# A change to a kernel

A Trainium2 kernel in raw Bass. Each change is traced through the code before it is run; then its result is given, and at the end why.

## The inputs

The reference program's inputs, by name, type and shape:

~~~text
x: float32 [64, 64, 256]
ctx_512: float32 [64, 64, 64]
L0_xattn_q_norm_w: float32 [256]
L0_xattn_k_norm_w: float32 [64]
L0_xattn_w_out: float32 [256, 256]
L0_ffn_input_ids: int32 [4, 128]
L0_ffn_gate_w: float32 [16, 256]
L0_ffn_gate_b: float32 [16]
L0_ffn_W1: float32 [16, 176, 256]
L0_ffn_W3: float32 [16, 176, 256]
L0_ffn_W2: float32 [16, 256, 176]
L0_ffn_Ws1: float32 [176, 256]
L0_ffn_Ws3: float32 [176, 256]
L0_ffn_Ws2: float32 [256, 176]
~~~

## The kernel

This version passes the check below. Parts that the changes do not touch are left out, as marked.

~~~python
import concourse.bass as bass
from concourse import mybir
from contextlib import ExitStack
RC = {"desc": 0, "tri": 16, "ia": 144, "ib": 160, "rev": 168, "tile": 200, "pos": 232, "blk": 240, "sel": 248}
def xattn_moe_kernel(
    nc: bass.Bass,
    x: bass.AP,
    ctx: bass.AP,
    qk_norm: bass.AP,
    w_out: bass.AP,
    gate_w: bass.AP,
    gate_b: bass.AP,
# ... lines 13 to 21 left out
):
# ... lines 23 to 25 left out
    AX = mybir.AxisListType
    P = 128
    TOK, D = x.shape
    TILES = TOK // P
    S = 64
    G, NH, NL, HD = 4, 2, 2, 16
    KV = G * HD
    E = gate_b.shape[-1]
    CAP = 128
    I2 = w13.shape[-1]
    I = I2 // 2
    IA, IB = 112, I - 112
    LN_EPS = 1e-5
    RMS_EPS = 1e-5
    FAR = 8192.0
    BLOCKS = TOK // 512
    WARM = (9, 3, 4)
    LATE = 3
    WRING = 4
    with ExitStack() as ctx_all:
        def keep(stack, name, shape, dt):
            return stack.enter_context(nc.sbuf_tensor(name, shape, dt))
        def sem(name):
            return ctx_all.enter_context(nc.semaphore(name))
        z_rows = nc.dram_tensor("z_rows", [TOK, D], f32).ap()
        X = keep(ctx_all, "X", [P, TILES, D], f32)
        ZT = keep(ctx_all, "ZT", [P, 2, TOK], f32)
        ident = keep(ctx_all, "ident", [P, P], f32)
        GW = keep(ctx_all, "GW", [P, 2, 32], f32)
        WS13 = keep(ctx_all, "WS13", [P, 2, I2], f32)
        WS2 = keep(ctx_all, "WS2", [P, 2, D], f32)
        rc = keep(ctx_all, "rc", [P, const_route.shape[1]], f32)
# ... lines 58 to 62 left out
        KH = keep(at, "KH", [P, 2, 2, P], f32)
# ... lines 64 to 71 left out
        WO = keep(at, "WO", [P, NL, D], f32)
# ... lines 73 to 81 left out
        QA = keep(at, "QA", [P, 2, NH, 2, P], bf16)
        KA = keep(at, "KA", [P, 2, 2, G * S], bf16)
        MX = keep(at, "MX", [P, 2, 16], bf16)
        MM = keep(at, "MM", [80, 2, P], bf16)
        PT = keep(at, "PT", [P, 2, NH, 2, 2, P], f32)
        VBD = keep(at, "VBD", [P, 2, 2, 2, 2, HD], f32)
        logsum = keep(at, "logsum", [P, 2 * P], f32)
        rsum = keep(at, "rsum", [P, 2 * P], f32)
        OT = keep(at, "OT", [P, 2, NL, 2, S], f32)
        Z = keep(at, "Z", [P, 2, D], f32)
        at.close()
        ff = ctx_all.enter_context(ExitStack())
        GA = keep(ff, "GA", [P, 2, 2, 512], f32)
        UA = keep(ff, "UA", [P, 2, 2, 512], f32)
        H = keep(ff, "H", [P, 2, 2, 512], f32)
        DS = keep(ff, "DS", [P, 2, 512], f32)
        OUTB = keep(ff, "OUTB", [P, 2, 2, 512], f32)
        LS = keep(ff, "LS", [P, 2, 512], f32)
        W13 = keep(ff, "W13", [P, WRING, 2, I2], f32)
        W2 = keep(ff, "W2", [P, WRING, 2, D], f32)
        XG = keep(ff, "XG", [P, WRING, D], f32)
        GB = keep(ff, "GB", [P, E], f32)
        RW = [keep(ff, f"RW{i}", [P, TILES * E], f32) for i in range(7)]
        RS = [keep(ff, f"RS{i}", [P, TILES], f32) for i in range(4)]
        MB = keep(ff, "MB", [P, TILES * E], bf16)
        trib = keep(ff, "trib", [P, P], bf16)
        onesb = keep(ff, "onesb", [P, P], bf16)
        cnt = keep(ff, "cnt", [P, E], f32)
        slot_i = keep(ff, "slot_i", [P, TILES * E], i32)
        ab_i = keep(ff, "ab_i", [P, 2, TILES * E], i32)
        HT = TILES // 4
# ... lines 113 to 119 stand in the diff
        hib = keep(ff, "hib", [P, TILES * E], bf16)
        lob = keep(ff, "lob", [P, TILES * E], bf16)
        wv = [keep(ff, f"wv{i}", [P, TILES * E], bf16) for i in range(4)]
        dg = keep(ff, "dg", [P, 2, NV * 8, 8], f32)
        dv = keep(ff, "dv", [P, 2, NV, 8], f32)
        dr = keep(ff, "dr", [P, 4, 8], f32)
        lay = keep(ff, "lay", [P, 4, 8, 16], f32)
        idx = keep(ff, "idx", [P, E], i32)
        wslot = keep(ff, "wslot", [P, E], f32)
        XE = keep(ff, "XE", [P, 2, 2, P], f32)
        SE = keep(ff, "SE", [P, 2, 2, P], f32)
        HE = keep(ff, "HE", [P, 2, 2, P], f32)
        YE = keep(ff, "YE", [P, WRING, D], f32)
        PS = ctx_all.enter_context(nc.psum_tensor("PS", [P, 8, 512], f32))
        B = [PS[:, i, :] for i in range(8)]
        plain_ps, swap_ps, max_ps, sc_ps, pv_ps, mix_ps = B[0], B[1], (B[2], B[3]), (B[4], B[5]), B[6], B[7]
        mixb = mix_ps[:, 256:320].bitcast(bf16)
        x_in = [sem(f"x_in{i}") for i in range(4)]
        ident_in, rope_in, attc_in, wout_in, ws_in, rc_in = (sem(n) for n in ("ident_in", "rope_in", "attc_in", "wout_in", "ws_in", "rc_in"))
        v_in = [sem(f"v_in{i}") for i in range(2)]
        zero_done, setup_pool = sem("zero_done"), sem("setup_pool")
        const_b, tables, warm_in = sem("const_b"), sem("tables"), sem("warm_in")
        stats_done, aggr_done, var_done = sem("stats_done"), sem("aggr_done"), sem("var_done")
        veps_done = sem("veps_done")
        rstd_done, xhat_done, khat_done = sem("rstd_done"), sem("xhat_done"), sem("khat_done")
        shift_done, swap_done = sem("shift_done"), sem("swap_done")
        qk_transposed, roped, qkt_done = sem("qk_transposed"), sem("roped"), sem("qkt_done")
        kbd_done = [sem(f"kbd_done{b}") for b in range(2)]
        ka_done, qa_done, max_scored, max_done = sem("ka_done"), sem("qa_done"), sem("max_scored"), sem("max_done")
        max_transposed, mm_done, scored, probs_done = sem("max_transposed"), sem("mm_done"), sem("scored"), sem("probs_done")
        pv_done, log_done, rsum_done, ot_done = sem("pv_done"), sem("log_done"), sem("rsum_done"), sem("ot_done")
        projected, x1_done, z_stats, z_aggr, z_var = sem("projected"), sem("x1_done"), sem("z_stats"), sem("z_aggr"), sem("z_var")
        z_done, z_transposed, zt_done = sem("z_done"), sem("z_transposed"), sem("zt_done")
        z_stored = [sem(f"z_stored{i}") for i in range(2)]
        def after(eng, s, n):
            if not isinstance(n, int) or n > 0:
                eng.wait_ge(s, n)
        FIRST, LOOP0, LOOP1, LAST = -2, 8, 30, TILES + 7
        DRAIN = TILES + 1
        X_CHUNKS = [(0, 1), (1, 4), (4, 8), (8, TILES)]
        def pipeline(eng, body):
            for t in range(FIRST, LOOP0):
                body(t, t % 2, t // 2)
            with eng.Fori(0, (LOOP1 - LOOP0) // 2) as i:
                for p in range(2):
                    body(i * 2 + (LOOP0 + p), p, i + LOOP0 // 2)
            for t in range(LOOP1, LAST):
                body(t, t % 2, t // 2)
        def active(t, lag):
            return not isinstance(t, int) or 0 <= t - lag < TILES
        def x_loaded(eng, t, lag):
            if isinstance(t, int):
# ... lines 172 to 177 stand in the diff
            after(eng, ka_done, u - 1)
            eng.tensor_tensor(KBD[:, q, b, :].rearrange("p (g k) -> p g k", g=G),
                              QKT[:, q, NL, b * S:(b + 1) * S].unsqueeze(1).to_broadcast([P, G, S]),
                              ropec[:, 2 * P:2 * P + G].unsqueeze(2).to_broadcast([P, G, S]), ALU.mult).then_inc(kbd_done[b], 1)
        xe_ps, ge_ps, ye_bank = (B[6], B[7]), (B[5], B[0]), (B[1], B[2])
        block = ctx_all.enter_context(nc.Block())
        lg_done, ls_done, lt_done, l_done = sem("lg_done"), sem("ls_done"), sem("lt_done"), sem("l_done")
        rt = sem("rt")
        exp_done, ln_done, sqrt_done = sem("exp_done"), sem("ln_done"), sem("sqrt_done")
        mask_done, prefix_done, cnt_done = sem("mask_done"), sem("prefix_done"), sem("cnt_done")
        hot_done, dispatched, lay_done, listed, lists_done = (
            sem("hot_done"), sem("dispatched"), sem("lay_done"), sem("listed"), sem("lists_done"))
# ... lines 190 to 195 stand in the diff
        xg_in = [sem(f"xg_in{i}") for i in range(WRING)]
        xe_t, xe_done, ge_done, se_done, he_done, ye_ps, ye_done = (
            sem("xe_t"), sem("xe_done"), sem("ge_done"), sem("se_done"), sem("he_done"), sem("ye_ps"), sem("ye_done"))
        added = sem("added")
        ctx_v = ctx.rearrange("(n k) (gp g2 d) -> n k gp g2 d", k=S, gp=2, g2=2)
        @block.sync
        def _(sp):
            x_v = x.rearrange("(n p) c -> p n c", p=P)
            c_v = ctx.rearrange("(n p) c -> p n c", p=P)
            def load_x(c):
                lo, hi = X_CHUNKS[c]
                sp.dma_start(C[:, lo:hi, :], c_v[:, lo:hi, :]).then_inc(x_in[c], 16)
                sp.dma_start(X[:, lo:hi, :], x_v[:, lo:hi, :]).then_inc(x_in[c], 16)
            load_x(0)
            sp.dma_start(ident[:, :], const_rope[:, 0:P]).then_inc(ident_in, 16)
            load_x(1)
            sp.dma_start(ropec[:, :], const_rope[:, P:3 * P + G]).then_inc(rope_in, 16)
            sp.dma_start(qkn[:, :, :], qk_norm).then_inc(rope_in, 16)
            sp.dma_start(attc[:, :], const_attn).then_inc(attc_in, 16)
            sp.dma_start(pickf[:, :], const_pick).then_inc(attc_in, 16)
            load_x(2)
            sp.dma_start(WO[:, :, :], w_out).then_inc(wout_in, 16)
            load_x(3)
            sp.dma_start(rc[:, :], const_route).then_inc(rc_in, 16)
            sp.dma_start(WS13[:, :, :], ws13).then_inc(ws_in, 16)
            sp.dma_start(WS2[0:IA, 0, :], ws2[0:IA, :]).then_inc(ws_in, 16)
            sp.dma_start(WS2[0:IB, 1, :], ws2[IA:I, :]).then_inc(ws_in, 16)
            sp.dma_start(GW[:, :, 0:E], gate_w).then_inc(ws_in, 16)
            def body(t, p, i2):
                if active(t, 2):
                    u, q = t - 2, p
                    if isinstance(t, int) and t == 2:
                        sp.wait_ge(zero_done, 1)
                    after(sp, pv_done, u - 1)
                    for g2 in range(2):
                        for b in range(2):
                            sp.dma_start(VBD[g2 * S:(g2 + 1) * S, q, b, :, g2, :],
                                         ctx_v[u * 2 + b, :, :, g2, :]).then_inc(v_in[q], 16)
                if active(t, 6):
                    u, q = t - 6, p
                    sp.wait_ge(z_done, u + 1)
                    sp.dma_start(z_rows[bass.ds(u * P, P), :] if not isinstance(u, int) else z_rows[u * P:(u + 1) * P, :],
                                 Z[:, q, :]).then_inc(z_stored[q], 16)
            pipeline(sp, body)
            sp.wait_ge(zt_done, TILES)
            sp.wait_ge(z_stored[0], 16 * (TILES // 2))
            sp.wait_ge(z_stored[1], 16 * (TILES // 2))
            sp.dma_start(GB[:, :], gate_b.to_broadcast([P, E])).then_inc(rc_in, 16)
            def load_w(e, r):
                sp.dma_start(W13[:, r, :, :], w13[e, :, :, :]).then_inc(w_in[r], 16)
                sp.dma_start(W2[0:IA, r, 0, :], w2[e, 0:IA, :]).then_inc(w_in[r], 16)
                sp.dma_start(W2[0:IB, r, 1, :], w2[e, IA:I, :]).then_inc(w_in[r], 16)
# ... lines 248 to 250 left out
            def store_res(n, k, slot, stored):
                sp.dma_start(out_v[n * 2 + k, :, :, :], OUTB[:, slot, k, :].rearrange("p (j c) -> p j c", j=2)).then_inc(stored, 16)
# ... lines 253 to 265 left out
        def _(pool):
# ... lines 267 to 271 left out
            def body(t, p, i2):
# ... lines 273 to 282 left out
                lo = 0 if active(t, -2) else 2
# ... lines 284 to 301 left out
            def block_h(m, q):
                pool.wait_ge(silu_done, m * 4 + 4)
                after(pool, dn_done, m - 1)
                pool.tensor_tensor(H[0:IA, q, 0, :], GA[0:IA, q, 0, :], UA[0:IA, q, 0, :], ALU.mult).then_inc(h_done, 1)
                pool.tensor_tensor(H[0:IB, q, 1, :], GA[0:IB, q, 1, :], UA[0:IB, q, 1, :], ALU.mult).then_inc(h_done, 1)
            def block_res(m, first):
                for k in range(2):
                    pool.wait_ge(dn_copied, m * 2 + (k + 1))
                    if not first:
                        pool.wait_ge(res_stored[k], m * 16)
                    pool.tensor_tensor(OUTB[:, 0, k, :].rearrange("p (j c) -> p j c", j=2),
                                       DS[:, k, :].rearrange("p (j c) -> p j c", j=2),
                                       X[:, bass.ds(m * 4 + 2 * k, 2), :] if not isinstance(m, int) else X[:, m * 4 + 2 * k:m * 4 + 2 * k + 2, :],
                                       ALU.add).then_inc(res_done, 1)
            def body_and_ffn(t, p, i2):
                body(t, p, i2)
                if isinstance(t, int) and t == DRAIN + 4:
                    pool.wait_ge(scored, TILES)
                    block_h(0, 0)
            pipeline(pool, body_and_ffn)
# ... lines 322 to 331 stand in the diff
                pool.indirect_dma_start(out=XG[:, e % WRING, :], out_offset=None, in_=z_rows,
                                        in_offset=bass.IndirectOffsetOnAxis(ap=idx[:, e:e + 1], axis=0)).then_inc(xg_in[e % WRING], 16)
            block_h(BLOCKS - 2, 0)
            pool.wait_ge(lists_done, 2)
            pool.wait_ge(z_stored[0], 16 * (TILES // 2))
# ... lines 337 to 343 stand in the diff
            for n in range(LATE):
                pool.wait_ge(late_stored[n], 32)
            for e in range(E):
                if e and WRING + e < E:
                    gather(WRING + e)
                pool.wait_ge(ye_done, e + 1)
                if e:
                    pool.wait_ge(added, 16 * e)
                pool.indirect_dma_start(out=out, out_offset=bass.IndirectOffsetOnAxis(ap=idx[:, e:e + 1], axis=0),
                                        in_=YE[:, e % WRING, :], in_offset=None, compute_op=ALU.add).then_inc(added, 16)
            pool.wait_ge(added, 16 * E)
        @block.scalar
        def _(act):
# ... lines 357 to 425 left out
            def block_silu(m, q, bank=0):
                act.wait_ge(gu_done, m * 3 + 3)
                after(act, h_done, (m - 1) * 2)
                act.activation(GA[0:IA, q, 0, :], B[bank][0:IA, :], ACT.Silu).then_inc(silu_done, 1)
                act.activation(UA[0:IA, q, 0, :], B[bank + 1][0:IA, :], ACT.Copy).then_inc(silu_done, 1)
                act.activation(GA[0:IB, q, 1, :], B[bank + 2][0:IB, :], ACT.Silu).then_inc(silu_done, 1)
                act.activation(UA[0:IB, q, 1, :], B[bank + 2][IB:2 * IB, :], ACT.Copy).then_inc(silu_done, 1)
            def block_dn(m):
                act.wait_ge(dn_done, m + 1)
                after(act, res_done, m * 2)
                for k in range(2):
                    act.activation(DS[:, k, :], B[3 + k][:, :], ACT.Copy).then_inc(dn_copied, 1)
            def body_and_ffn(t, p, i2):
# ... lines 439 to 441 left out
                elif isinstance(t, int) and t == DRAIN + 3:
                    act.wait_ge(roped, TILES * 2)
                    block_silu(0, 0)
            pipeline(act, body_and_ffn)
            block_silu(1, 1, 3)
            act.wait_ge(rt, 1)
            act.activation(RW[2][:, :], RW[1][:, :], ACT.Exp).then_inc(exp_done, 1)
# ... lines 449 to 460 stand in the diff
                for r in range(WRING):
                    q = r % 2
                    act.wait_ge(ge_done, n * WRING + (r + 1))
                    act.activation(SE[0:IA, q, 0, :], ge_ps[q][0:IA, 0:P], ACT.Silu).then_inc(se_done, 1)
                    act.activation(SE[0:IB, q, 1, :], ge_ps[q][0:IB, 2 * P:3 * P], ACT.Silu).then_inc(se_done, 1)
        @block.tensor
        def _(pe):
# ... lines 468 to 474 left out
            def body(t, p, i2):
                if active(t, 0):
# ... lines 477 to 482 left out
                    for v, bank in ((0, plain_ps), (1, swap_ps)):
                        for nl in range(NL):
                            pe.transpose(bank[:, nl * P:(nl + 1) * P], XH[:, q, v, nl * P:(nl + 1) * P], ident[:, :])
                        last = pe.transpose(bank[:, 2 * P:3 * P], KH[:, q, v, :], ident[:, :])
                    last.then_inc(qk_transposed, 1)
                def score(nh):
                    u, q = t - 2, p
                    rows = slice(nh * S, (nh + 1) * S)
                    for b in range(2):
                        for gp in range(2):
                            col = (b * 2 + gp) * P
                            pe.matmul(sc_ps[nh][:, col:col + P], KBD[rows, q, b, gp * P:(gp + 1) * P],
                                      QKT[rows, q, 0:NL, b * S:(b + 1) * S], start=(b == 0 and gp == 0), stop=False,
                                      skip_group_check=True)
# ... lines 497 to 501 left out
                if active(t, 7):
                    u, q = t - 7, (p + 1) % 2
                    pe.wait_ge(z_done, u + 1)
                    for c in range(2):
                        last = pe.transpose(mix_ps[:, c * P:(c + 1) * P], Z[:, q, c * P:(c + 1) * P], ident[:, :])
# ... lines 507 to 513 left out
                if active(t, 2):
                    score(1)
                    pe.wait_ge(mm_done, t - 1)
                    for nh in range(NH):
                        for b in range(2):
                            for gp in range(2):
                                col = (b * 2 + gp) * P
                                last = pe.matmul(sc_ps[nh][:, col:col + P], pick[:, (nh * 2 + b) * 2 + gp, :], MM[:, p, :],
                                                 start=False, stop=True, skip_group_check=True)
                    last.then_inc(scored, 1)
                if active(t, 1):
# ... lines 525 to 531 left out
                    for nh in range(NH):
                        for b in range(2):
                            last = pe.matmul(max_ps[nh][:, b * 256:(b + 1) * 256], QA[:, q, nh, b, :], KA[:, q, b, :],
                                             start=True, stop=True)
                    last.then_inc(max_scored, 1)
                if active(t, 3):
# ... lines 538 to 544 left out
                    for nh in range(NH):
                        for gp in range(2):
                            r0 = 32 * (2 * nh + gp)
                            for b in range(2):
# ... lines 549 to 551 left out
                                last = pe.matmul(pv_ps[r0:r0 + 32, (2 + b) * P:(3 + b) * P], attc[:, 512:544], probs,
                                                 start=True, stop=True)
                    last.then_inc(pv_done, 1)
                if active(t, 4):
# ... lines 556 to 565 left out
                    for nl in range(NL):
                        last = pe.matmul(mix_ps[:, 0:D], OT[:, q, nl, :, :].rearrange("p a b -> p (a b)"), WO[:, nl, :],
                                         start=(nl == 0), stop=(nl == NL - 1))
                    last.then_inc(projected, 1)
            GU = ((0, IA), (IA, 2 * IA), (2 * IA, I2))
            def gu_part(m, k, bank):
                cols = slice(m * 512, (m + 1) * 512)
                lo, hi = GU[k]
                for c in range(2):
                    last = pe.matmul(B[bank][0:hi - lo, :], WS13[:, c, lo:hi], ZT[:, c, cols], start=(c == 0), stop=(c == 1))
# ... lines 576 to 592 left out
            for k in range(2):
                for c in range(2):
                    for j in range(4):
                        n = k * 4 + j
                        last = pe.matmul(B[6 + k][32 * j:32 * j + 32, :], GW[:, c, :], ZT[:, c, n * 512:(n + 1) * 512],
                                         start=(c == 0), stop=(c == 1), skip_group_check=True)
                last.then_inc(lg_done, 1)
            pe.wait_ge(silu_done, 4)
            for k in range(2):
                pe.wait_ge(ls_done, k + 1)
                for c in range(4):
                    last = pe.transpose(B[k][:, c * P:(c + 1) * P], LS[:, k, c * P:(c + 1) * P], ident[:, :])
                last.then_inc(lt_done, 1)
            def block_gu(m):
                pe.wait_ge(silu_done, 4 if m == 2 else m * 4)
# ... lines 608 to 614 stand in the diff
                    after(pe, dn_copied, m * 2)
                for j in range(4):
                    o = B[3 + j // 2][:, (j % 2) * D:(j % 2 + 1) * D]
                    pe.matmul(o, H[0:IA, q, 0, j * P:(j + 1) * P], WS2[0:IA, 0, :], start=True, stop=False)
# ... lines 619 to 633 stand in the diff
                                         OBV[:, c % 2, i * 2 + h, :, :].rearrange("p v b -> p (v b)"),
                                         start=(c == 0 and i == 0), stop=(c == 3 and i == HT - 1), skip_group_check=True)
                last.then_inc(dispatched, 1)
            def lists():
                pe.wait_ge(lay_done, 1)
                for hv in range(4):
                    h, v = hv // 2, hv % 2
                    last = pe.matmul(B[6][:, v * E + h * 8:v * E + h * 8 + 8], lay[:, hv, :, :].rearrange("p b a -> p (b a)"),
                                     rc[:, RC["blk"]:RC["blk"] + 8], start=True, stop=True)
                last.then_inc(listed, 1)
            pe.wait_ge(silu_done, 8)
# ... lines 645 to 663 left out
            def expert_t(n, r):
# ... lines 665 to 668 left out
                for c in range(2):
                    last = pe.transpose(xe_ps[q][:, c * P:(c + 1) * P], XG[:, r, c * P:(c + 1) * P], ident[:, :])
                last.then_inc(xe_t, 1)
            def expert_gu(n, r):
# ... lines 673 to 677 left out
                for k, (lo, hi) in enumerate(((0, IA), (IA, 2 * IA), (2 * IA, I2))):
                    for c in range(2):
                        last = pe.matmul(ge_ps[q][0:hi - lo, k * P:(k + 1) * P], W13[:, r, c, lo:hi], XE[:, q, c, :],
# ... lines 681 to 713 left out
        def _(dve):
# ... lines 715 to 717 left out
            def rope_tables():
                dve.wait_ge(rope_in, 32)
                for v in range(2):
                    for nl in range(NL):
                        dve.tensor_scalar(ropet[:, v, nl, :], ropec[:, v * P:(v + 1) * P], qkn[:, v, nl:nl + 1], HD ** -0.5, ALU.mult, ALU.mult).then_inc(tables, 1)
                    dve.tensor_scalar(ropet[:, v, NL, :], ropec[:, v * P:(v + 1) * P], qkn[:, v, NL:NL + 1], None, ALU.mult).then_inc(tables, 1)
                dve.wait_ge(tables, 7)
            def body(t, p, i2):
# ... lines 726 to 760 left out
                if active(t, -2):
                    dve.wait_ge(aggr_done, (t + 3) * 2)
                    after(dve, shift_done, t + 1)
                    dve.tensor_scalar(veps[:, q:q + 1], mv[:, q, 1, 1:2], RMS_EPS, None, ALU.add).then_inc(veps_done, 1)
                    dve.tensor_scalar(var_in[:, q, 0:1], mv[:, q, 0, 1:2], 1.0 + RMS_EPS, LN_EPS * RMS_EPS, ALU.mult, ALU.add).then_inc(var_done, 1)
                    dve.tensor_scalar(negmean[:, q, 0:1], mv[:, q, 0, 0:1], -1.0, None, ALU.mult).then_inc(var_done, 1)
                if active(t, 6):
                    dve.wait_ge(z_aggr, t - 5)
                    after(dve, shift_done, t + 1)
                    dve.tensor_scalar(var_in[:, q, 2:3], mv[:, q, 2, 1:2], LN_EPS, None, ALU.add).then_inc(z_var, 1)
                    dve.tensor_scalar(negmean[:, q, 2:3], mv[:, q, 2, 0:1], -1.0, None, ALU.mult).then_inc(z_var, 1)
                if active(t, -2):
                    dve.wait_ge(veps_done, t + 3)
                    dve.scalar_tensor_tensor(out=var_in[:, q, 1:2], in0=mv[:, q, 1, 0:1], scalar=mv[:, q, 1, 0:1],
                                             in1=veps[:, q:q + 1], op0=ALU.mult, op1=ALU.add).then_inc(var_done, 1)
                if active(t, 5):
                    if not rolled:
                        dve.wait_ge(x1_done, t - 4)
                    dve.bn_stats(stats[:, q, 2, :], X[:, t - 5, :]).then_inc(z_stats, 1)
                if isinstance(t, int) and t == -2:
                    rope_tables()
                if active(t, 0):
                    u, q = t, p
                    dve.wait_ge(qk_transposed, u + 1)
                    after(dve, qkt_done, u)
                    for v, bank in ((0, plain_ps), (1, swap_ps)):
                        dve.tensor_tensor(rp[:, v, :], bank[:, 0:3 * P], ropet[:, v, :, :].rearrange("p a b -> p (a b)"), ALU.mult).then_inc(roped, 1)
                if active(t, -1):
                    u, q = t + 1, (p + 1) % 2
                    dve.wait_ge(rstd_done, u + 1)
                    cv = C[:, u, :].unsqueeze(1).to_broadcast([P, 2, KV])
                    dve.tensor_scalar(KH[:, q, 0, :].rearrange("p (a c) -> p a c", a=2), cv, rstd[:, p, 1:2], None, ALU.mult).then_inc(khat_done, 1)
                    cs = C[:, u, :].rearrange("p (g h d) -> p g h d", h=2, d=8)
                    ks = KH[:, q, 1, :].rearrange("p (a g h d) -> p a g h d", a=2, h=2, d=8)
                    for h in range(2):
                        dve.tensor_scalar(ks[:, :, :, 1 - h, :], cs[:, :, h, :].unsqueeze(1).to_broadcast([P, 2, G, 8]),
                                          rstd[:, p, 1:2], None, ALU.mult).then_inc(khat_done, 1)
                if active(t, 1):
                    u, q = t - 1, (p + 1) % 2
                    dve.wait_ge(max_scored, u + 1)
                    after(dve, max_transposed, u - 1)
                    dve.tensor_reduce(MX[:, q, :], PS[:, 2:4, :].rearrange("p n (a k) -> p (n a) k", k=S), AX.X, ALU.max).then_inc(max_done, 1)
            pipeline(dve, body)
            N = TILES * E
            step = [0]
            def link(ins):
                step[0] += 1
                ins.then_inc(rt, 1)
                dve.wait_ge(rt, step[0])
            def rcc(name, n):
                return rc[:, RC[name]:RC[name] + n]
            def te(ap):
                return ap.rearrange("p (n e) -> p n e", e=E)
            def per_tile(ap):
# ... lines 815 to 820 stand in the diff
            L = RW[0]
            for k in range(2):
                dve.wait_ge(lt_done, k + 1)
                dve.tensor_copy(L[:, k * 256:(k + 1) * 256].rearrange("p (j c e) -> p j c e", j=4, c=4),
                                B[k][:, :].rearrange("p (c j e) -> p j c e", c=4, j=4)[:, :, :, 0:E]).then_inc(l_done, 1)
# ... lines 826 to 831 stand in the diff
            for c in (-1.0 / 4, 1.0 / 3, -1.0 / 2, 1.0):
                link(dve.scalar_tensor_tensor(out=sr[:, :], in0=sr[:, :], scalar=c, in1=ex[:, :], op0=ALU.add, op1=ALU.mult))
            dve.wait_ge(ln_done, 1)
            link(dve.tensor_tensor(sr[:, :], sr[:, :], lg[:, :], ALU.subtract))
# ... lines 836 to 842 stand in the diff
            for n, hot in enumerate((hot1, hot2)):
                if n:
                    link(dve.scalar_tensor_tensor(out=key[:, :], in0=hot1[:, :], scalar=-3e38, in1=key[:, :], op0=ALU.mult, op1=ALU.add))
                link(dve.tensor_reduce(RS[0][:, :], te(key[:, :]), AX.X, ALU.max))
                link(dve.tensor_tensor(te(hot[:, :]), te(key[:, :]), per_tile(RS[0][:, :]), ALU.is_equal))
                link(dve.tensor_tensor(te(hot[:, :]), te(hot[:, :]), per_expert(rcc("desc", E)), ALU.mult))
                link(dve.tensor_reduce(RS[0][:, :], te(hot[:, :]), AX.X, ALU.max))
                link(dve.tensor_tensor(te(hot[:, :]), te(hot[:, :]), per_tile(RS[0][:, :]), ALU.is_equal))
# ... lines 851 to 880 stand in the diff
            link(dve.tensor_scalar(ab_i[:, 0, :], slot_i[:, :], 3, None, ALU.logical_shift_right))
# ... lines 882 to 902 stand in the diff
                                        rcc("blk", 8).unsqueeze(1).to_broadcast([P, NV * 8, 8]), ALU.mult)
            link(ins)
            link(dve.tensor_reduce(dv[:, :, :, :].rearrange("p h v b -> p (h v b)"), dg[:, :, :, :].rearrange("p h v e -> p (h v) e"), AX.X, ALU.add))
            drv = dr[:, :, :].rearrange("p (h v) b -> p h v b", v=2)
            dve.scalar_tensor_tensor(out=drv[:, :, 0, :], in0=dv[:, :, 3, :], scalar=float(P), in1=dv[:, :, 4, :], op0=ALU.mult, op1=ALU.add)
            link(dve.tensor_tensor(drv[:, :, 1, :], dv[:, :, 1, :], dv[:, :, 2, :], ALU.add))
            link(dve.tensor_tensor(drv[:, :, 1, :], drv[:, :, 1, :], dv[:, :, 0, :], ALU.add))
            dve.tensor_tensor(lay[:, :, :, :].rearrange("p v b a -> p (v b) a"),
                              dr[:, :, :].rearrange("p v b -> p (v b)").unsqueeze(2).to_broadcast([P, 32, 16]),
                              rcc("sel", 16).unsqueeze(1).to_broadcast([P, 32, 16]), ALU.mult).then_inc(lay_done, 1)
            dve.wait_ge(listed, 1)
            dve.tensor_copy(idx[:, :], B[6][:, 0:E]).then_inc(lists_done, 1)
            dve.tensor_copy(wslot[:, :], B[6][:, E:2 * E]).then_inc(lists_done, 1)
# ... lines 916 to 933 left out
            def he(e, r):
# ... lines 935 to 938 left out
                dve.tensor_tensor(HE[0:IB, q, 1, :], ge_ps[q][IB:2 * IB, 2 * P:3 * P], SE[0:IB, q, 1, :], ALU.mult).then_inc(he_done, 1)
            def ye(e, r):
# ... lines 941 to 943 left out
                dve.tensor_scalar(YE[:, r, :], ye_bank[q][:, 0:D], wslot[:, bass.ds(e, 1)] if not isinstance(e, int) else wslot[:, e:e + 1], None, ALU.mult).then_inc(ye_done, 1)
            def experts(n, first=False, last=False):
                for r in range(WRING):
                    e = n * WRING + r
                    if not (last and r == WRING - 1):
                        xe(e + 1, (r + 1) % WRING)
                    if first and r == 0:
                        ye(0, 0)
                    else:
                        he(e, r)
# ... lines 954 to 959 stand in the diff
            late_res(2)
            experts(0, first=True)
            with dve.Fori(1, E // WRING - 1) as n:
                experts(n)
            experts(E // WRING - 1, last=True)
            ye(E - 1, WRING - 1)
_INS = ["x", "ctx", "qk_norm", "w_out", "gate_w", "gate_b", "w13", "w2", "ws13", "ws2",
        "const_rope", "const_attn", "const_pick", "const_route"]
def _constants(np):
    p = np.arange(128)
    pos = np.arange(64)
# ... lines 971 to 985 left out
        for g2 in range(2):
# ... lines 987 to 1038 left out
~~~

## The check

Each version is built for the chip and then run in the instruction-level simulator with its race detector on. The run must end, and the outputs must be finite and agree with the reference within bounds. A version can fail by a data race, a semaphore race, a deadlock, NaN or inf, wrong values, a read of memory that it has not written, or a refusal by the build. The simulator fills memory that was never written with NaN and refuses most reads of bytes that still belong to an earlier tile. The race detector takes semaphore waits and drains, with what follows from them, as order. Queue order serves between TensorE's matmuls and transposes, except in the row-tile case below; on another engine it does not order a compute instruction's write after an earlier compute instruction's read, whatever the distance. It also counts as data races, when nothing orders them, two engines on one PSUM bank and 32-partition quadrant, reads included; two matmuls from different row tiles of one tiling mode into one bank and quadrant; and two Pool instructions in which different Q7 cores both read or both write the same 16 partitions, the cores being counted from each operand's start partition. A wait on an engine's compute instruction covers its earlier compute instructions. Most reads of SBUF or PSUM bytes last written under another tensor's name are refused, padding included.

## Change 1, to the kernel above

~~~diff
--- before.py
+++ after.py
@@ -113,7 +113,7 @@
         HN = HT * 2
         NV = 5
         OA = keep(ff, "OA", [P, 2, HN, 16, 8], bf16)
-        OBE = keep(ff, "OBE", [P, HN, 8, 8], bf16)
+        OBE = [LS[:, i, :].bitcast(bf16).rearrange("p (n b e) -> p n b e", b=8, e=8) for i in range(2)]
         OBV = keep(ff, "OBV", [P, 2, HN, NV, 64], bf16)
         iat = keep(ff, "iat", [P, 16, 8], bf16)
         ibt = keep(ff, "ibt", [P, 8, 8], bf16)
@@ -172,6 +172,8 @@
                 for c, (lo, _) in enumerate(X_CHUNKS):
                     if t - lag == lo:
                         eng.wait_ge(x_in[c], 32)
+        def quarter(t, c, n):
+            return t[:, c * HN * 8:(c + 1) * HN * 8].rearrange("p (n e) -> p n e", e=8).unsqueeze(2).to_broadcast([P, HN, n, 8])
         def key_blocks(eng, u, q, b):
             eng.wait_ge(qkt_done, u + 1)
             after(eng, scored, u - 1)
@@ -190,6 +192,9 @@
         gu_done, silu_done, h_done, dn_done, dn_copied, res_done, late_res_done = (
             sem("gu_done"), sem("silu_done"), sem("h_done"), sem("dn_done"), sem("dn_copied"), sem("res_done"),
             sem("late_res_done"))
+        late_h_done = sem("late_h_done")
+        weighed, part_copied, rest_done = sem("weighed"), sem("part_copied"), sem("rest_done")
+        coded, tiles_hot, pos_hot = sem("coded"), sem("tiles_hot"), sem("pos_hot")
         res_stored = [sem(f"res_stored{i}") for i in range(2)]
         late_stored = [sem(f"late_stored{i}") for i in range(LATE)]
         w_in = [sem(f"w_in{i}") for i in range(WRING)]
@@ -322,10 +327,29 @@
             pool.wait_ge(zt_done, TILES)
             block_h(1, 1)
             block_res(0, True)
-            with pool.Fori(0, BLOCKS // 2 - 2) as n:
-                for k in range(2):
-                    block_h(n * 2 + (2 + k), k)
-                    block_res(n * 2 + (1 + k), False)
+            def tile_codes(c):
+                pool.wait_ge(coded, c + 1)
+                if c >= 2:
+                    pool.wait_ge(dispatched, c - 1)
+                pool.tensor_tensor(OBV[:, c % 2, :, 3, :].rearrange("p n (b e) -> p n b e", e=8), OBE[c % 2],
+                                   quarter(wv[3], c, 8), ALU.mult).then_inc(tiles_hot, 1)
+            def weight_rest(k):
+                pool.wait_ge(part_copied, k + 1)
+                pool.tensor_tensor(RW[3][:, :], (RW[3] if k else RW[5])[:, :], wv[k][:, :], ALU.subtract).then_inc(rest_done, 1)
+            block_h(2, 0)
+            block_res(1, False)
+            block_h(3, 1)
+            weight_rest(0)
+            weight_rest(1)
+            block_res(2, False)
+            block_h(4, 0)
+            block_res(3, False)
+            tile_codes(0)
+            block_h(5, 1)
+            tile_codes(1)
+            block_res(4, False)
+            tile_codes(2)
+            tile_codes(3)
             def gather(e):
                 if e >= WRING:
                     pool.wait_ge(xe_t, e - WRING + 1)
@@ -337,7 +361,6 @@
             pool.wait_ge(z_stored[1], 16 * (TILES // 2))
             for e in range(WRING):
                 gather(e)
-            block_h(BLOCKS - 1, 1)
             gather(WRING)
             for k in range(2):
                 pool.wait_ge(res_stored[k], 16 * (BLOCKS - LATE))
@@ -449,12 +472,35 @@
             act.wait_ge(exp_done, 1)
             act.activation(RW[3][:, :], RW[2][:, :], ACT.Ln, bias=1.0).then_inc(ln_done, 1)
             block_dn(0)
-            act.wait_ge(rt, 10)
+            act.wait_ge(rt, 11)
             act.activation(RW[5][:, :], RW[1][:, :], ACT.Sqrt).then_inc(sqrt_done, 1)
-            with act.Fori(0, BLOCKS // 2 - 2) as n:
-                for k in range(2):
-                    block_silu(n * 2 + (2 + k), k)
-                    block_dn(n * 2 + (1 + k))
+            def pos_codes(c):
+                act.wait_ge(coded, c + 1)
+                if c >= 2:
+                    act.wait_ge(dispatched, c - 1)
+                act.activation(OBV[:, c % 2, :, 4, :], OBE[c % 2].rearrange("p n b e -> p n (b e)"), ACT.Identity,
+                               bias=0.0, scale=rc[:, RC["pos"]:RC["pos"] + 1]).then_inc(pos_hot, 1)
+            def weight_part(k):
+                if k:
+                    act.wait_ge(rest_done, k)
+                else:
+                    act.wait_ge(weighed, 1)
+                act.activation(wv[k][:, :], (RW[3] if k else RW[5])[:, :], ACT.Copy).then_inc(part_copied, 1)
+            block_silu(2, 0)
+            block_dn(1)
+            block_silu(3, 1)
+            weight_part(0)
+            block_dn(2)
+            weight_part(1)
+            weight_part(2)
+            block_silu(4, 0)
+            block_dn(3)
+            pos_codes(0)
+            block_silu(5, 1)
+            pos_codes(1)
+            block_dn(4)
+            pos_codes(2)
+            pos_codes(3)
             block_silu(BLOCKS - 2, 0)
             block_silu(BLOCKS - 1, 1)
             with act.Fori(0, E // WRING) as n:
@@ -608,7 +654,10 @@
                 for k in range(3):
                     gu_part(m, k, k)
             def block_down(m, q):
-                pe.wait_ge(h_done, m * 2 + 2)
+                if m == BLOCKS - 1:
+                    pe.wait_ge(late_h_done, 2)
+                else:
+                    pe.wait_ge(h_done, m * 2 + 2)
                 if m > BLOCKS - LATE:
                     pe.wait_ge(late_res_done, (m - (BLOCKS - LATE)) * 2)
                 else:
@@ -619,15 +668,13 @@
                     last = pe.matmul(o, H[0:IB, q, 1, j * P:(j + 1) * P], WS2[0:IB, 1, :], start=False, stop=True)
                 last.then_inc(dn_done, 1)
             def prefix():
-                pe.wait_ge(mask_done, 3)
-                pe.matmul(B[5][:, :], trib[:, :], MB[:, :], start=True, stop=False, skip_group_check=True)
-                for i in range(TILES - 1):
-                    later = B[5][:, (i + 1) * E:TILES * E].rearrange("p (n e) -> p n e", e=E)
-                    rep = MB[:, i * E:(i + 1) * E].unsqueeze(1).to_broadcast([P, TILES - 1 - i, E])
-                    pe.matmul(later, onesb[:, :], rep, start=False, stop=(i == TILES - 2), skip_group_check=True)
+                pe.wait_ge(mask_done, 1)
+                pe.matmul(B[5][:, :], trib[:, :], MB[:, :], start=True, stop=True)
                 pe.matmul(B[6][:, :], onesb[:, :], MB[:, :], start=True, stop=True).then_inc(prefix_done, 1)
             def dispatch(c):
                 pe.wait_ge(hot_done, c + 1)
+                pe.wait_ge(tiles_hot, c + 1)
+                pe.wait_ge(pos_hot, c + 1)
                 for i in range(HT):
                     for h, bank in ((0, B[7]), (1, B[5])):
                         last = pe.matmul(bank[:, 0:NV * 64], OA[:, c % 2, i * 2 + h, :, :].rearrange("p a e -> p (a e)"),
@@ -815,6 +862,8 @@
                 return ap.unsqueeze(2).to_broadcast([P, TILES, E])
             def per_expert(ap):
                 return ap.unsqueeze(1).to_broadcast([P, TILES, E])
+            def et(ap):
+                return ap.rearrange("p (e n) -> p e n", e=E)
             for k in range(2):
                 dve.wait_ge(lg_done, k + 1)
                 dve.tensor_copy(LS[:, k, :], B[6 + k][:, :]).then_inc(ls_done, 1)
@@ -826,6 +875,10 @@
             dve.wait_ge(l_done, 2)
             dve.wait_ge(rc_in, 32)
             link(dve.scalar_tensor_tensor(out=RW[1][:, :], in0=L[:, :], scalar=-1.0, in1=L[:, :], op0=ALU.mult, op1=ALU.min))
+            anew, tots = ab_i[:, 0, :].bitcast(f32), ab_i[:, 1, :].bitcast(f32)
+            link(dve.memset(anew, 1.0))
+            dve.memset(et(anew)[:, :, 0:1], 0.0)
+            dve.memset(et(tots)[:, :, 0:1], 0.0)
             ex, lg, sr = RW[2], RW[3], RW[4]
             dve.wait_ge(exp_done, 1)
             link(dve.tensor_scalar(sr[:, :], ex[:, :], 1.0 / 5, None, ALU.mult))
@@ -836,7 +889,12 @@
             link(dve.scalar_tensor_tensor(out=sr[:, :], in0=ex[:, :], scalar=1.0 / 16, in1=sr[:, :], op0=ALU.is_lt, op1=ALU.mult))
             link(dve.tensor_tensor(lg[:, :], lg[:, :], sr[:, :], ALU.add))
             link(dve.scalar_tensor_tensor(out=RW[1][:, :], in0=L[:, :], scalar=0.0, in1=lg[:, :], op0=ALU.max, op1=ALU.add))
-            assert step[0] == 10
+            assert step[0] == 11
+            dve.tensor_copy(trib[:, :], rcc("tri", P))
+            dve.memset(onesb[:, :], 1.0)
+            dve.tensor_copy(te(wv[3][:, :]), per_tile(rcc("tile", TILES)))
+            dve.tensor_copy(iat[:, :, :], rcc("ia", 16).unsqueeze(2).to_broadcast([P, 16, 8]))
+            dve.tensor_copy(ibt[:, :, :], rcc("ib", 8).unsqueeze(2).to_broadcast([P, 8, 8]))
             dve.wait_ge(sqrt_done, 1)
             sc, key, hot1, hot2 = RW[5], RW[0], RW[1], RW[2]
             link(dve.tensor_tensor(te(key[:, :]), te(sc[:, :]), per_expert(GB[:, :]), ALU.add))
@@ -851,30 +909,24 @@
             M = RW[3]
             link(dve.tensor_tensor(M[:, :], hot1[:, :], hot2[:, :], ALU.add))
             dve.tensor_copy(MB[:, :], M[:, :]).then_inc(mask_done, 1)
-            dve.tensor_copy(trib[:, :], rcc("tri", P)).then_inc(mask_done, 1)
-            dve.memset(onesb[:, :], 1.0).then_inc(mask_done, 1)
             wd = RW[5]
             link(dve.tensor_tensor(wd[:, :], sc[:, :], M[:, :], ALU.mult))
             link(dve.tensor_reduce(RS[1][:, :], te(wd[:, :]), AX.X, ALU.add))
             link(dve.reciprocal(RS[1][:, :], RS[1][:, :]))
-            link(dve.tensor_tensor(te(wd[:, :]), te(wd[:, :]), per_tile(RS[1][:, :]), ALU.mult))
-            rest = RW[6]
-            link(dve.tensor_copy(wv[0][:, :], wd[:, :]))
-            link(dve.tensor_tensor(rest[:, :], wd[:, :], wv[0][:, :], ALU.subtract))
-            link(dve.tensor_copy(wv[1][:, :], rest[:, :]))
-            link(dve.tensor_tensor(rest[:, :], rest[:, :], wv[1][:, :], ALU.subtract))
-            dve.tensor_copy(wv[2][:, :], rest[:, :])
-            dve.tensor_copy(te(wv[3][:, :]), per_tile(rcc("tile", TILES)))
-            dve.tensor_copy(iat[:, :, :], rcc("ia", 16).unsqueeze(2).to_broadcast([P, 16, 8]))
-            link(dve.tensor_copy(ibt[:, :, :], rcc("ib", 8).unsqueeze(2).to_broadcast([P, 8, 8])))
             no = RW[0]
-            link(dve.tensor_scalar(no[:, :], M[:, :], -1.0, 1.0, ALU.mult, ALU.add))
+            dve.tensor_scalar(no[:, :], M[:, :], -1.0, 1.0, ALU.mult, ALU.add)
+            dve.tensor_tensor(te(wd[:, :]), te(wd[:, :]), per_tile(RS[1][:, :]), ALU.mult).then_inc(weighed, 1)
             off, low, place = RW[1], RW[2], RW[4]
             link(dve.tensor_tensor(te(off[:, :]), te(no[:, :]), per_tile(rcc("rev", TILES)), ALU.mult))
+            before = RW[6]
             dve.wait_ge(prefix_done, 1)
-            link(dve.tensor_reduce(cnt[:, :], B[6][:, :].rearrange("p (n e) -> p e n", e=E), AX.X, ALU.add))
+            link(dve.tensor_copy(et(tots)[:, :, 1:TILES], B[6][:, 0:(TILES - 1) * E].rearrange("p (n e) -> p e n", e=E)))
+            dve.tensor_tensor(place[:, :], B[5][:, :], off[:, :], ALU.add)
+            link(dve.tensor_tensor_scan(before[:, :], anew, tots, 0.0, ALU.mult, ALU.add))
+            link(dve.tensor_tensor(cnt[:, :].unsqueeze(2), et(before[:, :])[:, :, TILES - 1:TILES],
+                                   B[6][:, (TILES - 1) * E:TILES * E].unsqueeze(2), ALU.add))
             link(dve.tensor_tensor(te(low[:, :]), te(no[:, :]), per_expert(cnt[:, :]), ALU.mult))
-            link(dve.tensor_tensor(place[:, :], B[5][:, :], off[:, :], ALU.add))
+            link(dve.tensor_tensor(te(place[:, :]), te(place[:, :]), before[:, :].rearrange("p (e n) -> p n e", e=E), ALU.add))
             link(dve.tensor_tensor(low[:, :], place[:, :], low[:, :], ALU.is_lt))
             link(dve.scalar_tensor_tensor(out=place[:, :], in0=low[:, :], scalar=FAR, in1=place[:, :], op0=ALU.mult, op1=ALU.add))
             link(dve.tensor_copy(slot_i[:, :], place[:, :]))
@@ -882,21 +934,22 @@
             link(dve.tensor_scalar(ab_i[:, 1, :], slot_i[:, :], 7, None, ALU.bitwise_and))
             link(dve.tensor_copy(hib[:, :], ab_i[:, 0, :]))
             link(dve.tensor_copy(lob[:, :], ab_i[:, 1, :]))
-            def quarter(t, c, n):
-                return t[:, c * HN * 8:(c + 1) * HN * 8].rearrange("p (n e) -> p n e", e=8).unsqueeze(2).to_broadcast([P, HN, n, 8])
+            dve.wait_ge(part_copied, 3)
             for c in range(4):
                 if c >= 2:
                     dve.wait_ge(dispatched, c - 1)
                 dve.tensor_tensor(OA[:, c % 2, :, :, :], iat[:, :, :].unsqueeze(1).to_broadcast([P, HN, 16, 8]),
                                   quarter(hib, c, 16), ALU.is_equal)
-                link(dve.tensor_tensor(OBE[:, :, :, :], ibt[:, :, :].unsqueeze(1).to_broadcast([P, HN, 8, 8]),
-                                       quarter(lob, c, 8), ALU.is_equal))
-                for v in range(4):
-                    dve.tensor_tensor(OBV[:, c % 2, :, v, :].rearrange("p n (b e) -> p n b e", e=8), OBE[:, :, :, :],
-                                      quarter(wv[v], c, 8), ALU.mult)
-                dve.tensor_scalar(OBV[:, c % 2, :, 4, :], OBE[:, :, :, :].rearrange("p n b e -> p n (b e)"),
-                                  rcc("pos", 1), None, ALU.mult).then_inc(hot_done, 1)
-                dve.wait_ge(hot_done, c + 1)
+                if c >= 2:
+                    dve.wait_ge(tiles_hot, c - 1)
+                    dve.wait_ge(pos_hot, c - 1)
+                dve.tensor_tensor(OBE[c % 2], ibt[:, :, :].unsqueeze(1).to_broadcast([P, HN, 8, 8]),
+                                  quarter(lob, c, 8), ALU.is_equal).then_inc(coded, 1)
+                dve.wait_ge(coded, c + 1)
+                for v in range(3):
+                    last = dve.tensor_tensor(OBV[:, c % 2, :, v, :].rearrange("p n (b e) -> p n b e", e=8), OBE[c % 2],
+                                             quarter(wv[v], c, 8), ALU.mult)
+                last.then_inc(hot_done, 1)
             dve.wait_ge(dispatched, 4)
             for h, bank in ((0, B[7]), (1, B[5])):
                 ins = dve.tensor_tensor(dg[:, h, :, :], bank[:, 0:NV * 64].rearrange("p (v e) -> p v e", e=8),
@@ -954,6 +1007,10 @@
                     if not (first and r < 2):
                         ye(e - 1, (r - 1) % WRING)
             late_res(0)
+            dve.wait_ge(silu_done, 4 * BLOCKS)
+            dve.wait_ge(dn_done, BLOCKS - 2)
+            for c, n in ((0, IA), (1, IB)):
+                dve.tensor_tensor(H[0:n, 1, c, :], GA[0:n, 1, c, :], UA[0:n, 1, c, :], ALU.mult).then_inc(late_h_done, 1)
             xe(0, 0)
             late_res(1)
             he(0, 0)
~~~

### Trace

1. The hunks, in order.
- OBE becomes two bf16 views of LS.
- `quarter` moves up. Seven semaphores are added: late_h_done, weighed, part_copied, rest_done, coded, tiles_hot, pos_hot.
- Pool's loop is unrolled for blocks 2 to 5, with `weight_rest` (RW[3], RW[5], wv) and `tile_codes` (OBV slice 3). `block_h(BLOCKS - 1, 1)` goes.
- ACT's loop is unrolled with `weight_part` (wv[0..2]) and `pos_codes` (OBV slice 4). The rt wait goes from 10 to 11.
- PE: `block_down` of the last block waits late_h_done. `prefix` keeps two matmuls, B[5] and B[6]. `dispatch` has two more waits.
- DVE: `et`, the memsets of anew and tots over ab_i, and the constants moved earlier. `no` stands before the wd product, and a scan into RW[6] is added. The code loop is rewritten, and block 7's H product moves to DVE.

2. Sizes. L takes 2*256 columns with j=4, c=4, so E is 16. MB fills 512 columns, so TILES is 32, BLOCKS 8, HT 8 and HN 16. One OBE half is 16*8*8 = 1024 bf16, and LS[:, i, :] is 512 f32, which is the same. LS was read by PE's transposes. DVE has passed `dve.wait_ge(lt_done, k + 1)` for both k before it writes OBE. The bytes keep the name LS, and SBUF use falls.

3. Does the step count hold? The new `link(dve.memset(anew, 1.0))` adds one before the assertion: 11, matched by ACT's wait. The partial memset of anew follows that link, so the two writes are ordered. The later links cover it and the tots memset before the scan.

4. Prefix values. tots[e, n] is the sum of tile n-1, with 0 at n=0; anew is 0 at n=0 and 1 elsewhere. The scan gives n=0: 0, n=1: s0, n=31: s0+...+s30. cnt adds B[6]'s last tile and gets the total. place becomes B[5] + off + before, read as "p (e n) -> p n e", which equals the removed accumulation. `pe.wait_ge(mask_done, 1)` suffices, since trib and onesb are written earlier on DVE than MB. Each of these DVE instructions has at most one PSUM input.

5. Splitting the weights. ACT's part 0 waits weighed 1 and reads RW[5]. Pool's rest 0 waits part_copied 1 and writes RW[3], which is also M. M's readers are the MB copy, the wd product and `no`, all issued before the instruction that increments weighed, so the wait covers them. Part 1 waits rest_done 1, rest 1 waits part_copied 2 and part 2 waits rest_done 2. DVE waits part_copied 3 before reading wv. That chain is ordered.

6. Progress there. Pool's rest 1 holds `block_res(2)`, while ACT must first do `block_dn(2)`. That needs dn_done 3 (H of block 2, done) and res_done 4 (blocks 0 and 1, done). No cycle forms. ACT's `block_silu(4)` needs h_done 6, and Pool's `block_res(3)` needs dn_copied 8; both come.

7. Code loop.
- c=0 and c=1 use separate halves. At c=2 DVE waits dispatched 1, tiles_hot 1 and pos_hot 1, so readers of OBE[0] and OBV[0] are finished.
- dispatched 1 itself rests on hot_done 1, so DVE's own old reads are covered also.
- At c=3 the same values are 2. `dve.wait_ge(coded, c + 1)` orders OBE before its use by DVE.
- PE waits all three producers. Pool and ACT wait dispatched c-1 before rewriting their slices.
- Whether PE's calls of `dispatch` fit the new queue positions lies in lines 645 to 663, which are left out.

8. Block 7's H. DVE waits silu_done 32 and dn_done 6, that is, block 5's down product has read H[:, 1]. GA and UA of block 7 are complete at 32. ACT's `block_silu(7)` needs h_done 12, which block 5 supplies. PE waits late_h_done 2, so the removed Pool block leaves no printed wait short. PE's order around `block_gu(7)` is left out too.

9. Links dropped in the weight section. The lines now run:
`dve.tensor_scalar(no[:, :], M[:, :], -1.0, 1.0, ALU.mult, ALU.add)`
`dve.tensor_tensor(te(wd[:, :]), ...).then_inc(weighed, 1)`
`link(dve.tensor_tensor(te(off[:, :]), te(no[:, :]), ...))`
What orders the write of RW[0] before the read? The last DVE wait before it belongs to the reciprocal's link, ahead of `no`. weighed is incremented but DVE never waits on it, and the wait inside the third line's link comes after that instruction has been issued. Before the change `no` had its own link.

10. Could queue order serve? The Trainium skill, on VectorE's DRAIN, states that a same-engine read-after-write is not made safe by the drain. It reports that in its measurement one intervening DVE op removed the stale read, and here the wd product stands between. That is a timing result; the detector's stated sources of order are semaphore waits and drains, and it grants queue order to TensorE. The passing body waits veps_done for a DVE-to-DVE read even though var_in and negmean instructions stand between. So RW[0] appears unordered. What keeps this open is that the detector's wording singles out write-after-read as unordered at any distance.

11. Other unlinked writes. place (RW[4]) is followed by the scan's link before it is read. OA is read only by PE, after hot_done. iat, ibt and wv[3] are followed by many links. None of these repeats step 9.

12. Weighing. Values, aliasing and the three-engine handoffs close on printed waits. The unseen PE order leaves some deadlock risk. The first fault met is the write of `no` and its read for `off`, with no wait between them, expected on every schedule if the detector asks for a wait. The forecast is a data race on RW[0], with real doubt because of the intervening instruction.

Verdict before the run: it fails with a data race (chance of passing: 45 in 100).

### Result

The version failed with a data race.

~~~text
RaceCondition: Single-core race (core 0)
READ(RW0) without proper synchronization with prior op WRITE(RW0) which is DVE instruction #720, but this READ is only synchronized with DVE instructions through #719.
Prior Instruction I-3419 : DVE TensorScalarPtr wait:S[rt]>=27 out=[dt.float32@RW0_set:[[512, 128], [1, 512]]] in=[dt.float32@RW3_set:[[512, 128], [1, 512]], -1, 1] op0=AluOpType.mult reverse0=False op1=AluOpType.add reverse1=False apply_transpose=False is_tensor_scalar_addr=False is_scalar_tensor_tensor=False is_tensor_tensor_scan=False negate_second_output=False 
Current Instruction I-3421 : DVE TensorTensor out=[dt.float32@RW1_set:[[512, 128], [1, 512]]] in=[dt.float32@RW0_set:[[512, 128], [1, 512]], dt.float32@rc_set+168:[[264, 128], [1, 32], [0, 16]]] op=AluOpType.mult  update:S[rt]++1
  F
~~~

## Trying a fix

Step 9 found this: DVE #720 is the write of `no` (RW0), I-3421 the read for `off`, and DVE's waits reach only #719. A wait for `weighed` 1, incremented after `no`, covers that write, adds no `rt` count and keeps the dropped link out.

~~~diff
--- before.py
+++ after.py
@@ -918,4 +918,5 @@
             dve.tensor_tensor(te(wd[:, :]), te(wd[:, :]), per_tile(RS[1][:, :]), ALU.mult).then_inc(weighed, 1)
             off, low, place = RW[1], RW[2], RW[4]
+            dve.wait_ge(weighed, 1)
             link(dve.tensor_tensor(te(off[:, :]), te(no[:, :]), per_tile(rcc("rev", TILES)), ALU.mult))
             before = RW[6]
~~~

The wd product carries the only increment of `weighed`, and a wait on it covers the earlier DVE write of `no`, so the read of RW0 becomes ordered. No semaphore count changes, no space is added, and the wait depends only on the `wd` product, issued earlier on DVE itself, so it cannot deadlock. The remaining risk is a second fault behind the first, in the handoffs of the code loop or in PE's left-out queue order; the printed waits there close. Chance of passing: 82 in 100.

The patched version passed the check.

The run confirms that `dve.wait_ge(weighed, 1)` cures the race and that no second fault stood behind it in this check; the patched version was not run on a chip. The wait also covers the `wd` product, whose result the `off` product does not read. `link(...)` on the `no` line would mend the fault too, but would hold the `wd` product, and with it ACT's part 0, behind `no`.

## Why change 1 failed

The deciding rule: a DVE read needs a wait that covers the earlier DVE write, or an explicit drain between them, even with another instruction between. In the passing kernel `link(dve.tensor_scalar(no[:, :], ...))` supplied that wait before the `off` product.

For a chip, the Trainium skill's VectorE page says the drain does not make a same-engine read-after-write safe, but also that one intervening DVE op removed the stale read when measured. The `wd` product is such an op, so harm is unlikely. This pair was not run on a chip, and the message is stricter than that measurement.

The trace in hindsight. Step 9 decided it and holds. Step 10 left open whether the detector demands a wait or an explicit drain for a DVE read-after-write with an instruction between; the result settles that it does. Steps 7 and 8 left PE's queue order open because its lines are left out, and step 12 kept some deadlock risk for it. The patched version leaves those lines alone and passes, so in this check the queue order there neither deadlocks nor races.

To carry over. When a change drops a `link` from a DVE write, look for a wait between that write and its first DVE reader that covers the write. An intervening instruction, or an increment DVE does not wait on, does not satisfy this detector.
